# A change to a kernel

A Trainium2 kernel in Tile for eight cores. Each change is traced through the code before it is run; then its result is given, and at the end why.

## The inputs

From the reference program:

~~~python
kernel_name = 'mk_macaron_d1_jaxref_r2_cab18e'
~~~

The reference program's inputs, by name, type and shape, before any split over the cores:

~~~text
L0_attn_inp: bfloat16 [4, 2048, 512]
L0_attn_W_in: bfloat16 [512, 2048]
L0_attn_conv_w: bfloat16 [4, 1, 1024]
L0_attn_conv_b: bfloat16 [1024]
L0_attn_W_x: bfloat16 [1024, 32]
L0_attn_W_dt: bfloat16 [1024, 1024]
L0_attn_b_dt: bfloat16 [1024]
L0_attn_W_out: bfloat16 [1024, 512]
L0_attn_A: bfloat16 [1024, 16]
L0_attn_D: bfloat16 [1024]
L0_ffn_W_r: bfloat16 [512, 512]
L0_ffn_W_k: bfloat16 [512, 512]
L0_ffn_W_v: bfloat16 [512, 512]
L0_ffn_mu_r: bfloat16 [512]
L0_ffn_mu_k: bfloat16 [512]
~~~

## The kernel

This version passes the check below.

~~~python
import numpy as np
import concourse.bass as bass
import concourse.tile as tile
from concourse import mybir
from concourse.libnrt import PhysicalAddress, get_dma_mask_from_physical, logical_to_physical_core_id
from concourse.kernels.custom_comms.operand import DstId, remote_transfer
F32 = mybir.dt.float32
BF16 = mybir.dt.bfloat16
ACT = mybir.ActivationFunctionType
ALU = mybir.AluOpType
DR = bass.MemoryType.DRAM
PS = bass.MemoryType.PSUM
T = 2048
FCH = [(0, 512), (512, 512), (1024, 512), (1536, 256), (1792, 256)]
MCH = [(0, 384), (384, 512), (896, 512), (1408, 256), (1664, 384)]
NF, NM = len(FCH), len(MCH)
def y_pieces(c):
    s, n = MCH[c]
    out = []
    for f, (fs, fn) in enumerate(FCH):
        h = fn // 2
        for r in range(2):
            a, b = max(s, fs + r * h), min(s + n, fs + r * h + h)
            if a < b:
                out.append((f, r, a - s, a - fs - r * h, b - a))
    return out
NS = 16
def input_shard_spec():
    return {
        "L0_attn_inp": (("core_a", "core_b"), None, None),
        "L0_attn_conv_w": (None, None, "hbm"),
        "L0_attn_conv_b": ("hbm",),
        "L0_attn_W_dt": (None, "hbm"),
        "L0_attn_b_dt": ("hbm",),
        "L0_attn_A": ("hbm", None),
        "L0_attn_D": ("hbm",),
    }
def kernel(tc, ins, outs):
    K(tc, ins, outs).run()
class K:
    def __init__(self, tc, ins, outs):
        self.tc, self.nc, self.ins, self.out = tc, tc.nc, ins, outs[0]
    def run(self):
        tc, nc = self.tc, self.nc
        from contextlib import ExitStack
        with ExitStack() as st:
            pool = lambda name, bufs, **k: st.enter_context(tc.tile_pool(name=name, bufs=bufs, **k))
            self.cst = pool("cst", 1)
            self.w = pool("work", 2)
            self.dram = pool("dram", 1, space=DR)
            self.pm = {"A": pool("pmA", 2, space=PS), "B": pool("pmB", 2, space=PS)}
            self.pb = pool("pb", 3, space=PS)
            self.py = pool("py", 1, space=PS)
            self.pid = nc.sync.partition_id()
            self.r = self.pid % 2
            d = self.dram
            self.xh_d = [d.tile([128, 4, FCH[f][1]], BF16, name=f"xh{f}") for f in range(NF)]
            self.u_d = [d.tile([2, 128, 4 * n], BF16, name=f"ud{c}") for c, (s, n) in enumerate(MCH)]
            self.y_d = [d.tile([2, 128, 4, n // 2], BF16, name=f"yd{f}") for f, (s, n) in enumerate(FCH)]
            self.h_d = [d.tile([128, 4], BF16, name=f"hd{c}") for c in range(NF)]
            self.o_d = [d.tile([8, n // 2, 512], BF16, name=f"od{c}") for c, (s, n) in enumerate(FCH)]
            self.res_d = [d.tile([n // 2, 512], F32, name=f"res{f}") for f, (s, n) in enumerate(FCH)]
            self.ct_d = [d.tile([NS, n], BF16, name=f"ctd{c}") for c, (s, n) in enumerate(MCH)]
            self.xh0 = self.w.tile([128, 2, 4, 256], BF16, tag="Cb", name="xh0s", bufs=6)
            self.ua0 = [self.w.tile([128, 4, MCH[0][1]], BF16, tag="Cb", name=f"ua0{r}", bufs=6) for r in range(2)]
            shared = [t[:] for t in [self.xh0] + self.ua0] + [t[:] for t in self.xh_d + self.u_d + self.y_d + self.h_d + self.o_d]
            nsem = NF + NM + NM + NF + NF
            with tc.collective(replica_groups=[list(range(8))], shared_outs=shared, sems=nsem) as cc:
                self.cc = cc
                sems = list(cc.sems)
                take = lambda k: [sems.pop(0) for _ in range(k)]
                self.s_x, self.s_u, self.s_y, self.s_h, self.s_o = take(NF), take(NM), take(NM), take(NF), take(NF)
                with tc.manual_schedule(engines={mybir.EngineType.Activation, mybir.EngineType.PE, mybir.EngineType.DVE, mybir.EngineType.Pool, mybir.EngineType.SP}):
                    self.body()
    LA, LB, LY = 5, 2, 9
    RATE = 2048
    def body(self):
        self.st, self.fin_x, self.fin_y = {}, set(), set()
        self.events, self.now, self.acc = [], 0, 0.0
        self.ievents, self.nitem = [], 0
        self.cols = self.credit = 0
        self.order = "CAB"
        self.solo = False
        c = self.consts_f()
        next(c)
        self.q = {"A": [c, self.consts_m()], "B": [self.F1(0, "B")]}
        self.wait = {"A": 0, "B": 0}
        self.RATE = 8192
        while self.q["B"] or self.q["A"]:
            self.tick()
        self.RATE = 2048
        self.solo = True
        self.halo_send0()
        self.solo = True
        self.q = {"A": [self.M(0, "A")], "B": [self.F1(1, "B")]}
        while self.q["A"]:
            self.tick()
        self.solo = False
        self.q["A"] = [self.M(c, "A") for c in range(1, NM)] + [self.F2(NF - 2, "A")]
        self.q["B"] += [self.F1(f, "B") for f in range(2, NF)] + [self.F2(f, "B") for f in range(NF - 2)]
        self.q["C"], self.wait["C"] = [self.F2(NF - 1, "C")], 0
        self.RATE = 2048
        items = [(c, ct, si) for c in range(NM) for ct in range(4) for si in range(NS)]
        for it in items[:self.LB]:
            self.bv(it)
        for k, it in enumerate(items):
            if k + self.LA < len(items):
                self.exp(items[k + self.LA])
            if k + self.LB < len(items):
                self.bv(items[k + self.LB])
            self.item(it)
            self.step_items()
            self.acc += (MCH[it[0]][1] + 50) / 562
            while self.acc >= 1:
                self.acc -= 1
                self.tick()
        while self.ievents:
            self.step_items()
        while any(self.q.values()) or self.events:
            self.RATE = 3072
            self.tick()
    def after_items(self, lag, fn):
        self.ievents.append((self.nitem + lag, fn))
    def step_items(self):
        self.nitem += 1
        due = [e for e in self.ievents if e[0] <= self.nitem]
        self.ievents = [e for e in self.ievents if e[0] > self.nitem]
        for _, fn in due:
            fn()
    def at(self, lag, fn):
        self.events.append((self.now + lag, fn))
    def tick(self):
        self.now += 1
        due = [e for e in self.events if e[0] <= self.now]
        self.events = [e for e in self.events if e[0] > self.now]
        for _, fn in due:
            fn()
        self.credit = min(self.credit, 0) + self.RATE
        for k in self.q:
            self.wait[k] -= 1
        busy = True
        while busy and self.credit > 0:
            busy = False
            for k in self.order:
                q = self.q.get(k)
                if not q or self.wait[k] > 0:
                    continue
                if self.solo and k == "B" and self.q["A"] and self.wait["A"] < 2:
                    continue
                self.cols = 0
                while q:
                    try:
                        self.wait[k] = next(q[0])
                        break
                    except StopIteration:
                        q.pop(0)
                self.credit -= self.cols
                busy = True
                break
    def mul(self, out, lhsT, rhs, n, **k):
        self.nc.tensor.matmul(out, lhsT, rhs, **k)
        self.cols += n
    def need(self, c):
        n = 0
        while c not in self.st:
            n += 1
            self.tick()
        if n:
            print("chunk", c, "late by", n)
    def pair_send(self, sem, make):
        tc, cc = self.tc, self.cc
        for arm in tc.SwitchCoreId([mybir.EngineType.Pool], n=128):
            me = arm.pa.phys
            rank = arm.logical % 2
            tr = []
            for dst_rank in range(2):
                sds = make(rank, dst_rank)
                pa = PhysicalAddress.from_phys((me & ~1) | ((me & 1) ^ rank ^ dst_rank))
                for i, sd in enumerate(sds):
                    e = 8 // len(sds)
                    tr.append(remote_transfer(
                        dst_ids=[DstId(rid=pa.rid, pnc=pa.pnc)],
                        dma_engine_mask=((1 << e) - 1) << (8 * dst_rank + e * i),
                        remote_sem=(sem[dst_rank] if isinstance(sem, tuple) else sem).sem,
                        src=sd[0], dst=sd[1]))
            if tr:
                cc.remote_dma_fused(tr)
    def consts_f(self):
        nc, c, ins, w = self.nc, self.cst, self.ins, self.w
        r = self.r
        self.x0 = self.f1_load(0)
        wn = {}
        for nm in ("r", "k", "v"):
            wn[nm] = w.tile([128, 4, 512], BF16, tag="h4", name="wnat", bufs=4)
            if nm == "r":
                nc.sync.dma_start(wn[nm][:], ins["L0_ffn_W_r"][:, :].rearrange("(a p) c -> p a c", p=128))
        idf = w.tile([128, 128], F32, tag="x1", name="idf", bufs=1)
        nc.scalar.dma_start(idf[:], nc.inline_tensor(np.eye(128, dtype=np.float32), name="ident_f")[:])
        def vec(name, k, dt=F32, eng=nc.sync):
            t = c.tile([128, k], BF16, name=name + "_b")
            eng.dma_start(t[:], ins[name][:].rearrange("(k p) -> p k", p=128))
            t2 = c.tile([128, k], F32, name=name + "_f")
            nc.vector.tensor_copy(t2[:], t[:])
            return t2
        self.vec = vec
        H = 8
        hx = w.tile([H, 512], BF16, tag="lno", name="hx", bufs=2)
        nc.vector.memset(hx[:], 0.0)
        self.mh = c.tile([128, 4], F32, name="mh")
        nc.vector.memset(self.mh[:], -0.5)
        inp = ins["L0_attn_inp"]
        for f, (fs, fn) in enumerate(FCH):
            h = fn // 2
            row = r * (h - 1) if f == 0 else r * h + (fs - 1)
            nc.sync.dma_start(hx[f:f + 1, :], inp[0, bass.ds(row, 1), :])
        for nm in ("k", "v"):
            nc.sync.dma_start(wn[nm][:], ins["L0_ffn_W_" + nm][:, :].rearrange("(a p) c -> p a c", p=128))
        self.idb = c.tile([128, 128], BF16, name="idb")
        nc.vector.tensor_copy(self.idb[:], idf[:])
        rm = c.tile([128, 1], F32, name="rmask")
        rtab = nc.inline_tensor(np.repeat(np.arange(8) % 2, 128).astype(np.float32).reshape(8, 128, 1), name="rtab")
        nc.sync.dma_start(rm[:], rtab[bass.ds(self.pid, 1), :, :].rearrange("a p f -> (a p) f"))
        self.rmask = rm
        mu = {"r": vec("L0_ffn_mu_r", 4, eng=nc.scalar), "k": vec("L0_ffn_mu_k", 4, eng=nc.scalar)}
        self.fw = {}
        def prep(nm):
            if nm == "v":
                wt = c.tile([128, 4, 512], BF16, name="wvT")
                self.fw[nm] = wt
            else:
                w1 = c.tile([128, 4, 512], BF16, name=f"w{nm}1")
                w2 = c.tile([128, 4, 512], BF16, name=f"w{nm}2")
                self.fw[nm] = (w1, w2)
                om = c.tile([128, 4], F32, name=f"om{nm}")
                nc.vector.tensor_scalar(om[:], mu[nm][:], -1.0, 1.0, ALU.mult, ALU.add)
            for k in range(4):
                ps = self.pm["A"].tile([128, 512], BF16, tag="mm", name="psT") if k % 2 else self.pb.tile([128, 512], BF16, tag="b", name="psT")
                for a in range(4):
                    nc.tensor.transpose(ps[:, a * 128:(a + 1) * 128], wn[nm][:, a, k * 128:(k + 1) * 128], self.idb[:])
                if nm == "v":
                    if k % 2:
                        nc.vector.tensor_scalar(wt[:, k, :], ps[:], 0.25, None, ALU.mult)
                    else:
                        nc.scalar.activation(wt[:, k, :], ps[:], ACT.Copy, scale=0.25)
                else:
                    nc.vector.tensor_scalar(w1[:, k, :], ps[:], mu[nm][:, k:k + 1], None, ALU.mult)
                    nc.scalar.activation(w2[:, k, :], ps[:], ACT.Identity, scale=om[:, k:k + 1])
        self.rs0 = self.ln_stats([self.x0[:, i, :] for i in range(FCH[0][1] // 256)])
        prep("r")
        hxn = self.ln_apply(hx[:], self.ln_stats([hx[:]], H), 0, H)
        ps = self.pm["A"].tile([128, 512], BF16, tag="mm", name="psT")
        for k in range(4):
            nc.tensor.transpose(ps[:, k * H:(k + 1) * H], hxn[0:H, k * 128:(k + 1) * 128], self.idb[0:H, 0:H])
        self.f1halo = c.tile([128, 4, H], BF16, name="f1halo")
        nc.vector.tensor_copy(self.f1halo[:].rearrange("p k f -> p (k f)"), ps[:, 0:4 * H])
        nc.vector.tensor_scalar(self.f1halo[:, :, 0], self.f1halo[:, :, 0], self.rmask[:], None, ALU.mult)
        yield 1
        yield 5
        prep("k")
        yield 3
        prep("v")
        yield 1
    def consts_m(self):
        nc, c, ins, r, vec = self.nc, self.cst, self.ins, self.r, self.vec
        def mat(t, src):
            nc.sync.dma_start(t[:], src)
            return t
        Win = ins["L0_attn_W_in"]
        self.wx_in = mat(c.tile([128, 4, 512], BF16, name="winx"), Win[:, bass.ds(r * 512, 512)].rearrange("(k p) m -> p k m", p=128))
        self.wz_in = mat(c.tile([128, 4, 512], BF16, name="winz"), Win[:, bass.ds(r * 512 + 1024, 512)].rearrange("(k p) m -> p k m", p=128))
        self.wdt = mat(c.tile([128, 8, 512], BF16, name="wdt"), ins["L0_attn_W_dt"][:, :].rearrange("(k p) m -> p k m", p=128))
        self.wxp = mat(c.tile([128, 8, 32], BF16, name="wxp"), ins["L0_attn_W_x"][:, :].rearrange("(k p) m -> p k m", p=128))
        self.wout = mat(c.tile([128, 8, 512], BF16, name="wout"), ins["L0_attn_W_out"][:, :].rearrange("(k p) m -> p k m", p=128))
        yield 1
        ab = mat(c.tile([128, 4, NS], BF16, name="Ab"), ins["L0_attn_A"][:, :].rearrange("(k p) s -> p k s", p=128))
        yield 1
        self.A = c.tile([128, 4, NS], F32, name="Af")
        nc.vector.tensor_copy(self.A[:], ab[:])
        self.bdt = vec("L0_attn_b_dt", 4)
        self.cb = vec("L0_attn_conv_b", 4)
        Df = vec("L0_attn_D", 4)
        cwb = c.tile([128, 4, 4], BF16, name="cwb")
        for j in range(4):
            nc.sync.dma_start(cwb[:, j, :], ins["L0_attn_conv_w"][j, 0, :].rearrange("(k p) -> p k", p=128))
        cw = c.tile([128, 4, 4], F32, name="cw")
        nc.vector.tensor_copy(cw[:], cwb[:])
        self.cdiag = c.tile([128, 4, 4, 128], BF16, name="cdiag")
        self.ddiag = c.tile([128, 4, 128], BF16, name="ddiag")
        for ct in range(4):
            for j in range(4):
                nc.vector.tensor_scalar(self.cdiag[:, ct, j, :], self.idb[:], cw[:, j, ct:ct + 1], None, ALU.mult)
            yield 1
            nc.vector.tensor_scalar(self.ddiag[:, ct, :], self.idb[:], Df[:, ct:ct + 1], None, ALU.mult)
        yield 1
        self.carry = c.tile([128, 4, NS], F32, name="carry")
        nc.vector.memset(self.carry[:], 0.0)
        self.xhalo = c.tile([128, 4, 4], BF16, name="xhalo")
        self.zero4 = c.tile([128, 4], BF16, name="zero4")
        nc.vector.memset(self.zero4[:], 0.0)
    def ln_stats(self, xs, p=128):
        nc, w = self.nc, self.w
        k = len(xs)
        mv = w.tile([128, 2, 2], F32, tag="mv", name="mv")
        for i, x in enumerate(xs):
            bs = w.tile([128, 6], F32, tag="bs", name="bs")
            nc.vector.bn_stats(bs[0:p, :], x)
            nc.vector.bn_aggr(mv[0:p, i, :], bs[0:p, :])
        nm = w.tile([128, 4], F32, tag="nm", name="nm")
        nc.vector.tensor_scalar(nm[0:p, 0:k], mv[0:p, 0:k, 1], 1e-5, None, ALU.add)
        nc.vector.tensor_scalar(nm[0:p, 2:2 + k], mv[0:p, 0:k, 0], -1.0, None, ALU.mult)
        rs = w.tile([128, 4], F32, tag="rs", name="rs", bufs=4)
        nc.gpsimd.tensor_tensor(rs[0:p, 0:k], nm[0:p, 0:k], self.mh[0:p, 0:k], ALU.pow)
        nc.gpsimd.tensor_tensor(rs[0:p, 2:2 + k], nm[0:p, 2:2 + k], rs[0:p, 0:k], ALU.mult)
        return rs
    def ln_apply(self, x, rs, i, p=128):
        o = self.w.tile([128, 512], BF16, tag="lno", name="lno", bufs=2)
        self.nc.scalar.activation(o[0:p, :], x, ACT.Identity, bias=rs[0:p, 2 + i:3 + i], scale=rs[0:p, i:i + 1])
        return o
    def mm(self, Q, dt=F32):
        if Q == "C":
            return self.pb.tile([128, 512], dt, tag="b", name="mmC")
        return self.pm[Q].tile([128, 512], dt, tag="mm", name="mm" + Q)
    def transpose_to(self, Q, dst3, src):
        nc = self.nc
        ps = self.mm(Q, BF16)
        for k in range(4):
            nc.tensor.transpose(ps[:, k * 128:(k + 1) * 128], src[:, k * 128:(k + 1) * 128], self.idb[:])
        self.cols += 512
        self.at(1, lambda: nc.scalar.activation(dst3, ps[:].rearrange("p (k t) -> p k t", k=4), ACT.Copy))
    def norm_T(self, Q, xs, dst, rs=None, post=None):
        if rs is None:
            rs = self.ln_stats(xs)
            yield 5
        os = [self.ln_apply(x, rs, i) for i, x in enumerate(xs)]
        yield 2
        for i, o in enumerate(os):
            self.transpose_to(Q, dst(i), o)
            if post:
                post(i, o)
            yield 1
        yield 1
    def ffn(self, Q, xT, h, fin, kab=dict(tag="ka", bufs=1), thb=dict(tag="th", bufs=2)):
        nc, w = self.nc, self.w
        nt = h // 128
        wr1, wr2 = self.fw["r"]
        ths = []
        def tanh(th, ps):
            self.at(1, lambda: nc.scalar.activation(th[:], ps[:], ACT.Tanh, scale=0.5))
        for i in range(nt):
            ps = self.mm(Q)
            for k in range(4):
                self.mul(ps[:], xT[:, k, 1 + 128 * i:129 + 128 * i], wr1[:, k, :], 512, start=(k == 0), stop=False)
                self.mul(ps[:], xT[:, k, 128 * i:128 + 128 * i], wr2[:, k, :], 512, start=False, stop=(k == 3))
                yield 0
            th = w.tile([128, 512], BF16, name="th", **thb)
            tanh(th, ps)
            ths.append(th)
            yield 1
        ka = w.tile([128, 4, 256], BF16, name="ka", **kab)
        wk1, wk2 = self.fw["k"]
        def relu2(m, ps):
            kr = w.tile([128, 256], BF16, tag="kr", name="kr", bufs=1)
            nc.scalar.activation(kr[:, 0:h], ps[:, 0:h], ACT.Relu)
            nc.scalar.activation(ka[:, m, 0:h], kr[:, 0:h], ACT.Square)
        for m in range(4):
            ps = self.mm(Q)
            for k in range(4):
                self.mul(ps[:, 0:h], wk1[:, k, m * 128:(m + 1) * 128], xT[:, k, 1:1 + h], h, start=(k == 0), stop=False)
                self.mul(ps[:, 0:h], wk2[:, k, m * 128:(m + 1) * 128], xT[:, k, 0:h], h, start=False, stop=(k == 3))
                if k == 1:
                    yield 0
            self.at(1, lambda m=m, ps=ps: relu2(m, ps))
            yield 1
        yield 1
        for i in range(nt):
            ps = self.mm(Q)
            for m in range(4):
                self.mul(ps[:], ka[:, m, 128 * i:128 * i + 128], self.fw["v"][:, m, :], 512, start=(m == 0), stop=(m == 3))
                if m == 1:
                    yield 0
            self.at(2, lambda i=i, ps=ps: fin(i, ths[i], ps))
            yield 1
        yield 2
    def f1_load(self, f):
        fs, fn = FCH[f]
        h = fn // 2
        x = self.w.tile([128, 2, 512], BF16, tag="f1x", name="f1x", bufs=1)
        inp = self.ins["L0_attn_inp"]
        self.nc.sync.dma_start(x[:, 0:h // 128, :], inp[0, bass.ds(self.r * h + fs, h), :].rearrange("(i p) d -> p i d", p=128))
        return x
    def F1(self, f, Q):
        nc, w = self.nc, self.w
        h = FCH[f][1] // 2
        nt = h // 128
        if f == 0:
            x = self.x0
        else:
            x = self.f1_load(f)
            yield 4
        xT = w.tile([128, 4, 257], BF16, tag="xT", name="xT", bufs=1)
        nc.vector.tensor_copy(xT[:, :, 0], self.f1halo[:, :, f])
        yield from self.norm_T(Q, [x[:, i, :] for i in range(nt)], lambda i: xT[:, :, 1 + 128 * i:129 + 128 * i], rs=self.rs0 if f == 0 else None)
        x1s = [w.tile([128, 512], F32, tag="x3", name="x1", bufs=2) for i in range(nt)]
        def fin(i, th, ps):
            nc.vector.scalar_tensor_tensor(x1s[i][:], th[:], 1.0, ps[:], ALU.add, ALU.mult)
            nc.gpsimd.tensor_tensor(x1s[i][:], x1s[i][:], x[:, i, :], ALU.add)
        yield from self.ffn(Q, xT, h, fin)
        yield 4
        x2T = w.tile([128, 4, h], BF16, tag=f"x2T{h}", name="x2T", bufs=1)
        def post(i, o):
            nc.gpsimd.tensor_tensor(x1s[i][:], x1s[i][:], o[:], ALU.add)
            nc.sync.dma_start(self.res_d[f][128 * i:128 * i + 128, :], x1s[i][:])
        yield from self.norm_T(Q, [x[:] for x in x1s], lambda i: x2T[:, :, 128 * i:128 * i + 128], post=post)
        yield 1
        xh = self.xh_d[f] if f else self.xh0
        self.pair_send(self.s_x[f], lambda rank, dr: [(x2T[:], xh[:, :, rank * h:rank * h + h] if f else xh[:, rank])])
        self.cc.wait_inc(self.s_x[f], 16, acquire=[xh[:]])
        self.fin_x.add(f)
        print("F1", f, "end", self.now)
        yield 1
    def load_xh(self, dst, lo, hi):
        for f, (fs, fn) in enumerate(FCH):
            a, b = max(lo, fs), min(hi, fs + fn)
            if f == 0:
                for r in range(2):
                    a, b = max(lo, 256 * r), min(hi, 256 * r + 256)
                    if a < b:
                        self.nc.sync.dma_start(dst[:, :, a - lo:b - lo], self.xh0[:, r, :, a - 256 * r:b - 256 * r])
            elif a < b:
                self.nc.sync.dma_start(dst[:, :, a - lo:b - lo], self.xh_d[f][:, :, a - fs:b - fs])
    def M(self, c, Q):
        nc, w = self.nc, self.w
        s, n = MCH[c]
        nb = n // 128
        first, last = c == 0, c == NM - 1
        lo, hi = (0 if first else s + 2), min(T, s + n + 2)
        nn = hi - lo
        off = lo - s
        while not all(f in self.fin_x for f, (fs, fn) in enumerate(FCH) if fs < hi):
            yield 1
        print("M", c, "start", self.now)
        yield 3
        if first:
            X = lambda k, a, b: [(self.xh0[:, r, k, max(a - 256 * r, 0):min(b - 256 * r, 256)], max(a, 256 * r), min(b, 256 * r + 256)) for r in range(2)]
        else:
            X = lambda k, a, b: [(xm[:, k, a:b], a, b)]
            xm = w.tile([128, 4, 516], BF16, tag="ua", name="xm", bufs=1)
            self.load_xh(xm, s, hi)
            yield 4
        base = 1 if first else 3
        xss = []
        def evx(ct, xs, ps):
            nc.scalar.activation(xs[:, base:base + nn], ps[:, 0:nn], ACT.Copy)
        def halo(ct, xs):
            if not last:
                nc.vector.tensor_copy(self.xhalo[:, ct, 0:3], xs[:, n:n + 3])
        for ct in range(4):
            xs = w.tile([128, 516], BF16, tag="xs", name="xs", bufs=4)
            if first:
                nc.vector.memset(xs[:, 0:1], 0.0)
            else:
                nc.vector.tensor_copy(xs[:, 0:3], self.xhalo[:, ct, 0:3])
            if last:
                nc.vector.memset(xs[:, base + nn:base + nn + 2], 0.0)
            ps = self.mm(Q)
            for p in range(len(X(0, off, off + nn))):
                for k in range(4):
                    x, a, b = X(k, off, off + nn)[p]
                    self.mul(ps[:, a - off:b - off], self.wx_in[:, k, ct * 128:(ct + 1) * 128], x, b - a, start=(k == 0), stop=(k == 3))
                    if k == 1:
                        yield 0
            self.at(1, lambda ct=ct, xs=xs, ps=ps: evx(ct, xs, ps))
            self.at(4, lambda ct=ct, xs=xs: halo(ct, xs))
            xss.append(xs)
            yield 1
        while c >= 2 and c - 2 not in self.fin_y:
            yield 1
        z = w.tile([128, 4, 512], BF16, tag="z", name="z")
        u = w.tile([128, 4, 512], BF16, tag="u", name="u")
        early = c <= 1
        def silu(t):
            nc.scalar.activation(t[:, :, 0:n], t[:, :, 0:n], ACT.Silu)
        for ct in range(4):
            ps = self.mm(Q)
            for j in range(4):
                self.mul(ps[:, 0:n], self.cdiag[:, ct, j, :], xss[ct][:, j:j + n], n, start=(j == 0), stop=(j == 3))
                if j == 1:
                    yield 0
            if first:
                nc.scalar.activation(u[:, ct, 0:n], ps[:, 0:n], ACT.Silu, bias=self.cb[:, ct:ct + 1])
            else:
                self.at(1, lambda ct=ct, ps=ps: nc.scalar.activation(u[:, ct, 0:n], ps[:, 0:n], ACT.Identity, bias=self.cb[:, ct:ct + 1]))
            yield 1
        ud = self.u_d[c]
        def usend():
            if first:
                self.pair_send(self.s_u[c], lambda rank, dr: [(u[:, k, 0:n], self.ua0[rank][:, k, :]) for k in range(4)])
                self.cc.wait_inc(self.s_u[c], 16, acquire=[t[:] for t in self.ua0])
                return
            self.pair_send(self.s_u[c], lambda rank, dr: [(u[:, k, 0:n], ud[rank, :, k * n:(k + 1) * n]) for k in range(4)])
            self.cc.wait_inc(self.s_u[c], 16, acquire=[ud[:]])
        if early:
            if not first:
                silu(u)
            yield 1
            usend()
        for ct in range(4):
            ps = self.mm(Q)
            for p in range(len(X(0, 0, n))):
                for k in range(4):
                    x, a, b = X(k, 0, n)[p]
                    self.mul(ps[:, a:b], self.wz_in[:, k, ct * 128:(ct + 1) * 128], x, b - a, start=(k == 0), stop=(k == 3))
                    if k == 1:
                        yield 0
            if first:
                nc.scalar.activation(z[:, ct, 0:n], ps[:, 0:n], ACT.Silu)
            else:
                self.at(1, lambda ct=ct, ps=ps: nc.scalar.activation(z[:, ct, 0:n], ps[:, 0:n], ACT.Copy))
            yield 1
        if not early:
            yield 1
            silu(u)
            silu(z)
            yield 1
            usend()
            yield 4
        if first:
            U = lambda k: self.ua0[k // 4][:, k % 4, :]
        else:
            ua = w.tile([128, 8, 512], BF16, tag="ua", name="ua", bufs=1)
            U = lambda k: ua[:, k, 0:n]
            for rr in range(2):
                nc.sync.dma_start(ua[:, rr * 4:rr * 4 + 4, 0:n], ud[rr].rearrange("p (k t) -> p k t", k=4))
        yield 4
        ps = self.mm(Q)
        for k in range(8):
            self.mul(ps[0:2 * NS, 0:n], self.wxp[:, k, :], U(k), n, start=(k == 0), stop=(k == 7))
            if k % 2 == 1:
                yield 0
        bc = w.tile([2 * NS, 512], BF16, tag="bc", name="bc", bufs=1)
        yield 1
        nc.scalar.activation(bc[:, 0:n], ps[0:2 * NS, 0:n], ACT.Copy)
        bt = w.tile([128, 4, NS], F32, tag="bt", name="bt")
        delta = w.tile([128, 4, 512], BF16, tag="delta", name="delta")
        dB = []
        def btr():
            nc.sync.dma_start(self.ct_d[c][:], bc[NS:2 * NS, 0:n])
            ps = self.mm(Q, BF16)
            for tb in range(nb):
                nc.tensor.transpose(ps[:, tb * NS:(tb + 1) * NS], bc[0:NS, tb * 128:(tb + 1) * 128], self.idb[0:NS, 0:NS])
            self.at(1, lambda: nc.scalar.activation(bt[:, 0:nb, :], ps[:, 0:nb * NS].rearrange("p (b s) -> p b s", s=NS), ACT.Copy))
            for tb in range(nb):
                self.at(3 + 4 * tb if c else 2 + tb, lambda tb=tb: diag(tb))
        def diag(tb):
            db = w.tile([128, NS, 128], BF16, tag="dB", name="dB", bufs=8)
            nc.gpsimd.affine_select(out=db[:], in_=bt[:, tb, :].unsqueeze(2).to_broadcast([128, NS, 128]), pattern=[[0, NS], [1, 128]],
                                    base=0, channel_multiplier=-1, compare_op=ALU.is_equal, fill=0.0)
            dB.append(db)
        for ct in range(4):
            ps = self.mm(Q)
            for k in range(8):
                self.mul(ps[:, 0:n], self.wdt[:, k, ct * 128:(ct + 1) * 128], U(k), n, start=(k == 0), stop=(k == 7))
                if k % 2 == 1:
                    yield 0
            self.at(1, lambda ct=ct, ps=ps: nc.scalar.activation(delta[:, ct, 0:n], ps[:, 0:n], ACT.Identity, bias=self.bdt[:, ct:ct + 1]))
            yield 1
            if ct == 0:
                btr()
                yield 1
        yield 1
        if early and not first:
            silu(z)
        nc.scalar.activation(delta[:, :, 0:n], delta[:, :, 0:n], ACT.Softplus)
        if first:
            self.st[c] = dict(delta=delta)
            items = [(0, 0, si) for si in range(self.LA)]
            for it in items:
                self.exp(it)
        yield 3
        vT = []
        def tr(ct):
            ps = self.mm(Q, BF16)
            for tb in range(nb):
                nc.tensor.transpose(ps[:, tb * 128:(tb + 1) * 128], v[:, ct, tb * 128:(tb + 1) * 128], self.idb[:])
            vt = w.tile([128, 512], BF16, tag="vT", name="vT", bufs=6)
            if first:
                nc.vector.tensor_copy(vt[:, 0:n], ps[:, 0:n])
            else:
                self.at(1, lambda: nc.scalar.activation(vt[:, 0:n], ps[:, 0:n], ACT.Copy))
            vT.append(vt)
        v = w.tile([128, 4, 512], BF16, tag="ua", name="v", bufs=1)
        nc.vector.tensor_tensor(v[:, :, 0:n], delta[:, :, 0:n], u[:, :, 0:n], ALU.mult)
        yield 1
        for ct in range(4):
            tr(ct)
            yield 1
        yield 1
        while len(dB) < nb:
            yield 1
        Cb = []
        for g in range(4):
            cb = w.tile([128, 4, 512], BF16, tag="Cb", name="Cb", bufs=6)
            nc.sync.dma_start(cb[:, :, 0:n], self.ct_d[c][4 * g:4 * g + 4, :].unsqueeze(0).to_broadcast([128, 4, n]))
            Cb.append(cb)
        print("M", c, "end", self.now)
        self.st.setdefault(c, {}).update(u=u, z=z, delta=delta, vT=vT, dB=dB, Cb=Cb)
        yield 1
    def exp(self, it):
        c, ct, si = it
        self.need(c)
        n = MCH[c][1]
        S = self.st[c]
        a = self.w.tile([128, 512], F32, tag="a", name="a", bufs=7)
        self.nc.scalar.activation(a[:, 0:n], S["delta"][:, ct, 0:n], ACT.Exp, scale=self.A[:, ct, si:si + 1])
        S["a", ct, si] = a
    def bv(self, it):
        c, ct, si = it
        S = self.st[c]
        b = self.pb.tile([128, 512], F32, tag="b", name="b")
        for tb in range(MCH[c][1] // 128):
            self.nc.tensor.matmul(b[:, tb * 128:(tb + 1) * 128], S["vT"][ct][:, tb * 128:(tb + 1) * 128], S["dB"][tb][:, si, :], start=True, stop=True)
        S["b", ct, si] = b
    def item(self, it):
        c, ct, si = it
        nc, w = self.nc, self.w
        n = MCH[c][1]
        S = self.st[c]
        g, q = si // 4, si % 4
        if q == 0:
            S["h4"] = w.tile([128, 4, 512], BF16, tag="h4", name="h4", bufs=4)
        h4 = S["h4"]
        init = 0.0 if c == 0 else self.carry[:, ct, si:si + 1]
        nc.vector.tensor_tensor_scan(h4[:, q, 0:n], S.pop(("a", ct, si))[:, 0:n], S.pop(("b", ct, si))[:, 0:n], init, ALU.mult, ALU.add)
        if q < 3:
            return
        if c < NM - 1:
            nc.gpsimd.tensor_copy(self.carry[:, ct, 4 * g:4 * g + 4], h4[:, :, n - 1])
        nc.gpsimd.tensor_tensor(h4[:, :, 0:n], h4[:, :, 0:n], S["Cb"][g][:, :, 0:n], ALU.mult)
        for q in range(4):
            self.after_items(self.LY - 2 + q // 2, lambda q=q: self.ysum(c, ct, g, q, h4))
    def ysum(self, c, ct, g, q, h4):
        nc = self.nc
        n = MCH[c][1]
        S = self.st[c]
        if g == 0 and q == 0:
            S["y"] = self.py.tile([128, 512], F32, tag="y", name="yps")
        y = S["y"]
        nc.tensor.matmul(y[:, 0:n], self.idb[:], h4[:, q, 0:n], start=(g == 0 and q == 0), stop=False)
        if g < 3 or q < 3:
            return
        nc.tensor.matmul(y[:, 0:n], self.ddiag[:, ct, :], S["u"][:, ct, 0:n], start=False, stop=True)
        self.after_items(2, lambda: self.gate(c, ct, y))
    def gate(self, c, ct, y):
        nc = self.nc
        n = MCH[c][1]
        z = self.st[c]["z"]
        nc.vector.tensor_tensor(z[:, ct, 0:n], y[:, 0:n], z[:, ct, 0:n], ALU.mult)
        if ct < 3:
            return
        self.at(2, lambda: self.ysend(c, z))
    def ysend(self, c, z):
        pcs = y_pieces(c)
        def mk(rank, dr):
            return [(z[:, k, a0:a0 + ln], self.y_d[f][rank, :, k, o:o + ln]) for (f, rk, a0, o, ln) in pcs if rk == dr for k in range(4)]
        self.pair_send(self.s_y[c], mk)
        self.cc.wait_inc(self.s_y[c], 16, acquire=[self.y_d[f][:] for f in sorted({p[0] for p in pcs})])
        self.fin_y.add(c)
        print("y", c, "sent", self.now)
        del self.st[c]
    def gather(self, sem, od, src):
        tc, cc = self.tc, self.cc
        for arm in tc.SwitchCoreId([mybir.EngineType.Pool], n=128):
            node = arm.pa.node_id
            base = arm.logical - arm.logical % 8
            phys = lambda r: logical_to_physical_core_id(base + r, node)
            mask = lambda r: 0x00FF if r == 0 else get_dma_mask_from_physical(phys(r), phys(0))
            rank = arm.logical % 8
            pa = PhysicalAddress.from_phys(phys(0), node_id=node)
            cc.remote_dma_fused([remote_transfer(dst_ids=[DstId(rid=pa.rid, pnc=pa.pnc)], dma_engine_mask=mask(rank),
                                                 remote_sem=sem.sem, src=src, dst=od[rank].rearrange("(i p) d -> p i d", p=128))])
            if rank == 0:
                cc.wait_inc(sem, sum(mask(r).bit_count() for r in range(8)), acquire=[od[:]])
    def halo_send0(self):
        z4 = self.zero4
        def mk(rank, dr):
            return [(z4[:], self.h_d[0][:])] if rank == dr == 0 else []
        self.pair_send((self.s_h[0], None), mk)
    def F2(self, f, Q):
        nc, w = self.nc, self.w
        s, n = FCH[f]
        h = n // 2
        nt = h // 128
        while not all(c in self.fin_y for c in range(NM) if MCH[c][0] < s + n):
            yield 1
        print("F2", f, "start", self.now)
        yield 5
        big = (lambda tag, bufs: dict(tag=tag, bufs=bufs)) if Q == "B" else (lambda tag, bufs: dict(tag="dB", bufs=8))
        ym = w.tile([128, 8, 256], BF16, name="ym", **big("ym", 1))
        for rr in range(2):
            nc.sync.dma_start(ym[:, rr * 4:rr * 4 + 4, 0:h], self.y_d[f][rr])
        x3s = [w.tile([128, 512], F32, name="x3", **big("x3", 2)) for i in range(nt)]
        for i in range(nt):
            nc.sync.dma_start(x3s[i][:], self.res_d[f][128 * i:128 * i + 128, :])
        yield 5
        xT = w.tile([128, 4, 257], BF16, name="xT", **big("xT", 1))
        for i in range(nt):
            ps = self.mm(Q)
            for k in range(8):
                self.mul(ps[:], ym[:, k, 128 * i:128 * i + 128], self.wout[:, k, :], 512, start=(k == 0), stop=(k == 7))
                if k % 2 == 1:
                    yield 0
            self.at(2, lambda i=i, ps=ps: nc.vector.tensor_tensor(x3s[i][:], x3s[i][:], ps[:], ALU.add))
            yield 1
        yield 2
        yield from self.norm_T(Q, [x[:] for x in x3s], lambda i: xT[:, :, 1 + 128 * i:129 + 128 * i])
        yield 2
        hl = w.tile([128, 4], BF16, tag="hl", name="hl")
        nc.vector.tensor_copy(hl[:], xT[:, :, h])
        def mk(rank, dr):
            if rank == dr or (rank == 1 and f == NF - 1):
                return []
            return [(hl[:], self.h_d[f if rank == 0 else f + 1][:])]
        self.pair_send((self.s_h[f + 1] if f + 1 < NF else None, self.s_h[f]), mk)
        self.cc.wait_inc(self.s_h[f], 8, acquire=[self.h_d[f][:]])
        yield 5
        hin = w.tile([128, 4], BF16, tag="hin", name="hin")
        nc.sync.dma_start(hin[:], self.h_d[f][:])
        yield 4
        nc.vector.tensor_copy(xT[:, :, 0], hin[:])
        yield 1
        ob = w.tile([128, 2, 512], BF16, name="ob", **big("ob", 1))
        def fin(i, th, ps):
            t = w.tile([128, 512], F32, tag="x1", name="x1", bufs=1)
            nc.vector.scalar_tensor_tensor(t[:], th[:], 1.0, ps[:], ALU.add, ALU.mult)
            nc.gpsimd.tensor_tensor(ob[:, i, :], t[:], x3s[i][:], ALU.add)
        yield from self.ffn(Q, xT, h, fin, dict(tag="ka", bufs=1) if Q == "B" else dict(tag="delta" if Q == "A" else "u", bufs=2), dict(tag="th", bufs=2) if Q == "B" else dict(tag="xs", bufs=4))
        od = self.o_d[f]
        self.gather(self.s_o[f], od, ob[:, 0:nt, :])
        def store():
          with self.tc.If(self.pid == 0):
            nc.sync.dma_start(self.out[:, s:s + n, :], od[:].rearrange("(b r) t d -> b (r t) d", r=2))
        print("F2", f, "end", self.now)
        self.at(25 if f < NF - 2 else 30, store)
        yield 1
~~~

## The check

Each version is built for the chip and then run in the instruction-level simulator with its race detector on. The run must end, and the outputs must be finite and agree with the reference within bounds. A version can fail by a data race, a semaphore race, a deadlock, NaN or inf, wrong values, a read of memory that it has not written, or a refusal by the build. The simulator fills memory that was never written with NaN and refuses most reads of bytes that still belong to an earlier tile. Tile gives a tile its slot at its first write; tiles of one tag take their slots in the order in which the code first writes them, while other ready work may be reordered; a deadlock over slots is found when the kernel is built.

## Change 1, to the kernel above

~~~diff
--- before.py
+++ after.py
@@ -83,21 +83,20 @@
         self.solo = False
         c = self.consts_f()
         next(c)
-        self.q = {"A": [c, self.consts_m()], "B": [self.F1(0, "B")]}
-        self.wait = {"A": 0, "B": 0}
-        self.RATE = 8192
+        self.q = {"A": [c, self.consts_m()], "B": [self.F1(0, "B")], "C": [self.F1(1, "C")]}
+        self.wait = {"A": 0, "B": 0, "C": 2}
+        self.order = "BAC"
+        self.RATE = 4096
         while self.q["B"] or self.q["A"]:
             self.tick()
-        self.RATE = 2048
-        self.solo = True
+        self.order = "CAB"
         self.halo_send0()
-        self.solo = True
-        self.q = {"A": [self.M(0, "A")], "B": [self.F1(1, "B")]}
-        while self.q["A"]:
+        self.q["A"] = [self.M(0, "A"), self.F1(2, "A")] + [self.M(c, "A") for c in range(2, NM)] + [self.F2(NF - 2, "A")]
+        self.q["B"] = [self.M(1, "B")] + [self.F1(f, "B") for f in range(3, NF)] + [self.F2(f, "B") for f in range(NF - 2)]
+        self.wait = {"A": 0, "B": 0, "C": 0}
+        while "Cb" not in self.st.get(0, {}):
             self.tick()
-        self.solo = False
-        self.q["A"] = [self.M(c, "A") for c in range(1, NM)] + [self.F2(NF - 2, "A")]
-        self.q["B"] += [self.F1(f, "B") for f in range(2, NF)] + [self.F2(f, "B") for f in range(NF - 2)]
+        assert not self.q["C"]
         self.q["C"], self.wait["C"] = [self.F2(NF - 1, "C")], 0
         self.RATE = 2048
         items = [(c, ct, si) for c in range(NM) for ct in range(4) for si in range(NS)]
@@ -145,7 +144,7 @@
                 q = self.q.get(k)
                 if not q or self.wait[k] > 0:
                     continue
-                if self.solo and k == "B" and self.q["A"] and self.wait["A"] < 2:
+                if self.credit <= 0:
                     continue
                 self.cols = 0
                 while q:
@@ -156,7 +155,6 @@
                         q.pop(0)
                 self.credit -= self.cols
                 busy = True
-                break
     def mul(self, out, lhsT, rhs, n, **k):
         self.nc.tensor.matmul(out, lhsT, rhs, **k)
         self.cols += n
@@ -381,10 +379,10 @@
             self.at(2, lambda i=i, ps=ps: fin(i, ths[i], ps))
             yield 1
         yield 2
-    def f1_load(self, f):
+    def f1_load(self, f, **kw):
         fs, fn = FCH[f]
         h = fn // 2
-        x = self.w.tile([128, 2, 512], BF16, tag="f1x", name="f1x", bufs=1)
+        x = self.w.tile([128, 2, 512], BF16, name="f1x", **(kw or dict(tag="f1x", bufs=1)))
         inp = self.ins["L0_attn_inp"]
         self.nc.sync.dma_start(x[:, 0:h // 128, :], inp[0, bass.ds(self.r * h + fs, h), :].rearrange("(i p) d -> p i d", p=128))
         return x
@@ -392,21 +390,24 @@
         nc, w = self.nc, self.w
         h = FCH[f][1] // 2
         nt = h // 128
+        big = (lambda tag, bufs: dict(tag=tag, bufs=bufs)) if Q != "C" else (lambda tag, bufs: dict(tag="dB", bufs=8))
+        while f > 2 and f - 1 not in self.fin_x:
+            yield 1
         if f == 0:
             x = self.x0
         else:
-            x = self.f1_load(f)
+            x = self.f1_load(f, **big("f1x", 1))
             yield 4
-        xT = w.tile([128, 4, 257], BF16, tag="xT", name="xT", bufs=1)
+        xT = w.tile([128, 4, 257], BF16, name="xT", **big("xT", 1))
         nc.vector.tensor_copy(xT[:, :, 0], self.f1halo[:, :, f])
         yield from self.norm_T(Q, [x[:, i, :] for i in range(nt)], lambda i: xT[:, :, 1 + 128 * i:129 + 128 * i], rs=self.rs0 if f == 0 else None)
-        x1s = [w.tile([128, 512], F32, tag="x3", name="x1", bufs=2) for i in range(nt)]
+        x1s = [w.tile([128, 512], F32, name="x1", **big("x3", 2)) for i in range(nt)]
         def fin(i, th, ps):
             nc.vector.scalar_tensor_tensor(x1s[i][:], th[:], 1.0, ps[:], ALU.add, ALU.mult)
             nc.gpsimd.tensor_tensor(x1s[i][:], x1s[i][:], x[:, i, :], ALU.add)
-        yield from self.ffn(Q, xT, h, fin)
+        yield from self.ffn(Q, xT, h, fin, big("ka", 1), dict(tag="th", bufs=2) if Q != "C" else dict(tag="vT", bufs=6))
         yield 4
-        x2T = w.tile([128, 4, h], BF16, tag=f"x2T{h}", name="x2T", bufs=1)
+        x2T = w.tile([128, 4, h], BF16, name="x2T", **big(f"x2T{h}", 1))
         def post(i, o):
             nc.gpsimd.tensor_tensor(x1s[i][:], x1s[i][:], o[:], ALU.add)
             nc.sync.dma_start(self.res_d[f][128 * i:128 * i + 128, :], x1s[i][:])
@@ -588,7 +589,7 @@
             else:
                 self.at(1, lambda: nc.scalar.activation(vt[:, 0:n], ps[:, 0:n], ACT.Copy))
             vT.append(vt)
-        v = w.tile([128, 4, 512], BF16, tag="ua", name="v", bufs=1)
+        v = w.tile([128, 4, 512], BF16, name="v", **(dict(tag="h4", bufs=4) if first else dict(tag="ua", bufs=1)))
         nc.vector.tensor_tensor(v[:, :, 0:n], delta[:, :, 0:n], u[:, :, 0:n], ALU.mult)
         yield 1
         for ct in range(4):
@@ -597,14 +598,19 @@
         yield 1
         while len(dB) < nb:
             yield 1
-        Cb = []
-        for g in range(4):
-            cb = w.tile([128, 4, 512], BF16, tag="Cb", name="Cb", bufs=6)
-            nc.sync.dma_start(cb[:, :, 0:n], self.ct_d[c][4 * g:4 * g + 4, :].unsqueeze(0).to_broadcast([128, 4, n]))
-            Cb.append(cb)
         print("M", c, "end", self.now)
-        self.st.setdefault(c, {}).update(u=u, z=z, delta=delta, vT=vT, dB=dB, Cb=Cb)
-        yield 1
+        self.st.setdefault(c, {}).update(u=u, z=z, delta=delta, vT=vT, dB=dB, Cb={})
+        for g in range(2):
+            self.load_cb(c, g)
+        yield 1
+    def load_cb(self, c, g):
+        S = self.st.get(c, {}).get("Cb")
+        if S is None or g in S:
+            return
+        n = MCH[c][1]
+        cb = self.w.tile([128, 4, 512], BF16, tag="Cb", name="Cb", bufs=6)
+        self.nc.sync.dma_start(cb[:, :, 0:n], self.ct_d[c][4 * g:4 * g + 4, :].unsqueeze(0).to_broadcast([128, 4, n]))
+        S[g] = cb
     def exp(self, it):
         c, ct, si = it
         self.need(c)
@@ -626,6 +632,8 @@
         n = MCH[c][1]
         S = self.st[c]
         g, q = si // 4, si % 4
+        if q == 0 and ct == 0 and g < 2:
+            self.load_cb(c, g + 2)
         if q == 0:
             S["h4"] = w.tile([128, 4, 512], BF16, tag="h4", name="h4", bufs=4)
         h4 = S["h4"]
@@ -636,6 +644,8 @@
         if c < NM - 1:
             nc.gpsimd.tensor_copy(self.carry[:, ct, 4 * g:4 * g + 4], h4[:, :, n - 1])
         nc.gpsimd.tensor_tensor(h4[:, :, 0:n], h4[:, :, 0:n], S["Cb"][g][:, :, 0:n], ALU.mult)
+        if ct == 3 and g < 2:
+            self.load_cb(c + 1, g + 2)
         for q in range(4):
             self.after_items(self.LY - 2 + q // 2, lambda q=q: self.ysum(c, ct, g, q, h4))
     def ysum(self, c, ct, g, q, h4):
~~~

### Trace

1. Hunks in order.
 - `body`: `F1(1, "C")` joins the opening phase. M(1) moves to queue B beside M(0) on A. F1(2) runs on A before M(2). The item loop begins once `st[0]` holds "Cb". Orders, rates and waits change.
 - `tick`: the solo clause and the `break` go, so one pass serves every queue that is due while credit lasts.
 - `f1_load`/`F1`: on "C" the f1x, xT, x1, ka and x2T tiles use tag `dB` (8 slots), and th uses `vT` (6 slots). F1(3) and F1(4) wait for the previous F1.
 - M: v of chunk 0 moves from `ua` to `h4`.
 - `load_cb`: two Cb tiles load at M's end and the others in `item`.

2. Is any Cb used before it is loaded, or are its six slots overrun? `xh0` and the two `ua0` tiles hold three. Chunk 0 loads g=0,1 at M(0)'s end, g=2 at item (0,0,0) and g=3 at item (0,0,4). The fourth tile needs one of those three slots, whose last readers, up to M(0)'s dt matmuls, are already issued. `S["Cb"][g]` is first read at q==3, after these loads. Chunk 1's g=0,1 make 4+2=6, with xh0 released after M(1)'s `load_xh`. Its g=2,3 come at ct==3, after the multiply that last reads the old g. `load_cb(NM, ...)` returns on `S is None`. Closed.

3. Tag `dB`: F1(1) writes f1x, xT, two x1, ka and x2T, which is 6 tiles; M(0) adds 3 and M(1) adds 4. The largest F1 tile is xT at 2056 bytes, below dB's 4096. The ninth tile needs the slot of one of F1(1)'s tiles; even f1x's last reader (`fin`) is issued long before. M(0)+M(1) need 7. M(2) passes `c - 2 not in self.fin_y` before it makes its dB tiles. Closed.

4. Tag `lno` (2 slots) now has F1(0) and F1(1) in flight. F1(0) applies at tick 1 and transposes at ticks 3 and 4. F1(1) loads at 2, takes stats at 6, applies at 11 and transposes at 13 and 14. F1(0)'s second norm applies at 28 and transposes at 30 and 31. F1(1)'s second apply comes about tick 36, after the phase ends and `wait` is reset. No overlap.

5. Does M(1) read `xhalo` before M(0) writes it? M(0) starts at tick 36 and runs its x projection at ticks 39 to 42; its halo copies are due at 43 to 46. F1(1) sets fin_x at 42, so M(1) starts then, loads xm at 45 and copies xhalo from 49. Closed by tick order on the vector queue.

6. Tag `ua` (1 slot): M(0) no longer uses it. M(1) writes xm, ua and v in turn. M(2) follows the whole of F1(2) on A, some 40 ticks after M(0), so xm of chunk 2 comes after v of chunk 1. For v of chunk 0 in `h4`: three wnat tiles fill three of the four slots and v takes the fourth. Closed.

7. Tag `vT` has 6 slots. F1(1) writes two th tiles there, M(0) four vT tiles and M(1) four more. Chunk 0's vT[ct] stays live until `bv` of item (0,ct,15). With all of chunk 0 live only two slots remain, so M(1)'s vT[2] needs one chunk 0 tile released and vT[3] needs two. Chunk 0 releases vT[0] after bv of item 15 and vT[1] after bv of item 31. With LB=2, bv of item 31 is issued at k=29. Where in the item loop is M(1)'s vT[3] written?

8. M(0), at RATE 4096: conv at ticks 43–46, z at 48–51, wxp at 56–57, dt at 58–64, softplus at 66, v at 69, transposes at 70–73, end at about 75.
 M(1): x at 49–52, conv at 53–56, z at 58–61, ua load at 62, wxp at 66, dt ct0 at 68. Each later dt ct costs 4×1024 columns, a full tick's credit, and takes two ticks: ct1 at 71, ct2 at 73, ct3 at 75. Then come softplus near 78, v near 81 and `tr(0)`..`tr(3)` near 82–85. The copy of vT[3] is queued by `self.at(1, ...)` for about tick 86.

9. The item loop starts after tick 75. One item adds (384+50)/562 = 0.772 tick, so 11 ticks are about 14 items. The vT[3] copy is therefore issued near k=14, with bv issued to about item 16 and exp to about item 19. F1(2) on A does not delay M(1) much: it is in its load and statistics waits then. The shortfall against k=29 is about 15 items, or 11 ticks, more than the error of this count. vT[2] is itself marginal, since it needs bv of item 15, issued at k=13.

10. Does that wait resolve? The copy is `nc.scalar.activation(vt[:, 0:n], ps[:, 0:n], ACT.Copy)`, inside `tc.manual_schedule` naming Activation, PE and DVE. If those engines keep the written order, every later `exp` sits behind it; the Trainium skill's PSUM page says the scalar queue is strict FIFO. The copy waits for the release of chunk 0's vT[1], i.e. bv of items 16 to 31 on PE. These need `pb` slots (3), each freed by a scan. Each scan needs its `a` tile, and exps beyond about item 19 stand behind the blocked copy. So ACT waits for PE, PE for DVE, and DVE for ACT: a cycle.

11. Would the earlier schedule have met it? There M(1) followed M(0) on A and ran some 37 or more ticks beside the items, about 48 items, so vT[1] was released before vT[3] was written. The overlap in this change removes that distance.

12. Remaining places. `v`, th and x2T are legal operands of the same shapes as before. Semaphores are per chunk and their counts are unchanged. PSUM stays at 2+2+3+1 = 8 banks. F1(3) and F1(4) are guarded by fin_x. `assert not self.q["C"]` holds, as F1(1) ends near tick 43.

13. Forecast: the only fault found is the slot cycle on `vT`, with M(1)'s fourth tile written about 15 items too early. It should appear as a deadlock when the build allocates slots. The remaining doubt is whether the scheduler may move the later exps ahead of the blocked copy.

Verdict before the run: it deadlocks (chance of passing: 24 in 100).

### Result

The version deadlocked.

~~~text
concourse.bass_interp.DeadlockException: Deadlock detected!
Tile Cb_2275 (needed by I-2276, InstDMACopy from kernel.py::612) is waiting for a slot of tag 'Cb' (without tag= or offset=, a tile's tag is its name) of pool 'work' (bufs=6); all of that tag's slots are held by Cb_1615, Cb_1617, Cb_1642, Cb_1682, Cb_1838, Cb_1840.
Tile vT_1804 (needed by I-1823, InstActivation from kernel.py::590) is waiting for a slot of tag 'vT' (without tag= or offset=, a tile's tag is its name) of pool 'work' (bufs=6); all of that tag's slots are held by vT_1579, vT_1594, vT_1603, vT_1751, vT_1767, vT_1783.
If the tiles on a line above must be live at the same time, raise bufs= for their tag or give some of them another tag.
Core 0, ins I-1825, InstActivation from kernel.py::620 deadlocked waiting for instruction I-1823, InstActivation from kernel.py::590 to start in instruction I-1825
Core 0, ins I-1843, InstActivation from kernel.py::620 deadlocked waiting for instruction I-1825, InstActivation from kernel.py::620 to start in instruction I-1843
Core 0, ins I-1850, InstActivation from kernel.py::327 deadlocked waiting for instruction I-1843, InstActivation from kernel.py::620 to start in instruction I-1850
Core 0, ins I-1857, InstActivation from kernel.py::620 deadlocked waiting for instruction I-1850, InstActivation from kernel.py::327 to start in instruction I-1857
Core 0, ins I-1857, InstActivation from kernel.py::620 deadlocked waiting for instruction I-1843, InstActivation from kernel.py::620 to start in instruction I-1857
Core 0, ins I-1874, InstActivation from kernel.py::327 deadlocked waiting for instruction I-1866, InstActivation from kernel.py::620 to start in instruction I-1874
Core 0, ins I-1876, InstActivation from kernel.py::620 deadlocked waiting for instruction I-1874, InstActivation from kernel.py::327 to start in instruction I-1876
Core 0, ins I-1887, InstMatmult from kernel.py::159 deadlocked waiting for
~~~

## Trying a fix

Steps 7 to 10 found this: `vT_1804` is M(1)'s fourth tile, and its copy I-1823 finds the six slots of `vT` held by three chunk 0 tiles and M(1)'s first three. The exps I-1825 and I-1843 stand behind it. `Cb_2275` likely waits only for multiplies this blocks; the message is cut.

~~~diff
--- before.py
+++ after.py
@@ -78,4 +78,5 @@
         self.st, self.fin_x, self.fin_y = {}, set(), set()
         self.events, self.now, self.acc = [], 0, 0.0
+        self.nbv = 0
         self.ievents, self.nitem = [], 0
         self.cols = self.credit = 0
@@ -440,4 +441,6 @@
         while not all(f in self.fin_x for f, (fs, fn) in enumerate(FCH) if fs < hi):
             yield 1
+        while c == 2 and 1 not in self.st:
+            yield 1
         print("M", c, "start", self.now)
         yield 3
@@ -594,4 +597,6 @@
         yield 1
         for ct in range(4):
+            while self.nbv < 4 * NS * (c - 1) + NS * (ct - 1):
+                yield 1
             tr(ct)
             yield 1
@@ -627,4 +632,5 @@
             self.nc.tensor.matmul(b[:, tb * 128:(tb + 1) * 128], S["vT"][ct][:, tb * 128:(tb + 1) * 128], S["dB"][tb][:, si, :], start=True, stop=True)
         S["b", ct, si] = b
+        self.nbv += 1
     def item(self, it):
         c, ct, si = it
~~~

M(1) writes vT[2] after 16 issued `bv` calls and vT[3] after 32, so the needed readers precede each copy. `need(1)` comes at k=59, past both counts, so the new wait ends. Two more slots would cost 2048 bytes where roughly 1400 seem free. Holding v in `ua` longer endangers M(2)'s xm, hence the second wait. The later schedule, F1(3), F1(4) and the Cb hand-over, never ran and may hide another fault. Chance of passing: 66 in 100.

The patched version passed the check.

The run confirms that the patched version passes the check; it was not run on a chip. The counter cures the cycle by writing M(1)'s last two transposes after the `bv` calls that read the tiles they replace. Those transposes are still written among chunk 0's items, only later in them. The `c == 2` wait was not tested alone and is not proven needed. That roughly 1400 bytes were free is an estimate.

## Why change 1 failed

A slot is released only after its tile's last reader, so a write that needs the slot must not stand, in its engine's written order, ahead of work that this reader needs. The rule comes from the slot counts and `tc.manual_schedule`. Before the change M(1) followed M(0) on A, so enough of chunk 0's `bv` calls were written before M(1)'s last vT copies.

On a chip. The build stops while the instructions are being ordered, so no program exists and nothing reaches a chip.

The trace in hindsight. Steps 7 to 10 decided it: slot count, write time, then the Activation, DVE and PE cycle.

Step 2's order of Cb loads holds while the items advance; the patched version keeps it unchanged and passes.

The tick figures in steps 8 and 9 are estimates, not run. The doubt left in step 13, whether later exps could pass the blocked copy, is settled: they wait behind it.

To carry over. When a change lets two chunks of a pipeline overlap, count for each shared tag the tiles both chunks hold at once, and check whether the blocked write stands ahead, in its engine's written order, of the work that would release a slot.
